# A change to a kernel

A Trainium2 kernel in Tile for eight cores. Each change is traced through the code before it is run; then its result is given, and at the end why.

## The inputs

From the reference program:

~~~python
kernel_name = 'mk_macaron_d1_jaxref_r4_17347d'
~~~

The reference program's inputs, by name, type and shape, before any split over the cores:

~~~text
L0_attn_x: bfloat16 [4, 1024, 512]
L0_attn_wq: bfloat16 [512, 512]
L0_attn_wk: bfloat16 [512, 128]
L0_attn_wv: bfloat16 [512, 128]
L0_attn_wo: bfloat16 [512, 512]
L0_attn_gq: bfloat16 [1, 4, 128]
L0_attn_gk: bfloat16 [1, 128]
L0_ffn_gate_w: bfloat16 [32, 512]
L0_ffn_bias: bfloat16 [32]
L0_ffn_w_gate: bfloat16 [32, 256, 512]
L0_ffn_w_up: bfloat16 [32, 256, 512]
L0_ffn_w_down: bfloat16 [32, 512, 256]
L0_ffn_sg: bfloat16 [256, 512]
L0_ffn_su: bfloat16 [256, 512]
L0_ffn_sd: bfloat16 [512, 256]
~~~

## The kernel

This version passes the check below.

~~~python
import numpy as np
import ml_dtypes
import concourse.bass as bass
from concourse import mybir
BF = mybir.dt.bfloat16
F32 = mybir.dt.float32
I32 = mybir.dt.int32
AF = mybir.ActivationFunctionType
OP = mybir.AluOpType
AX = mybir.AxisListType
RG = [list(range(8))]
CAP = 192
C = 48
NB = 4
FB = 2
def input_shard_spec():
    return {}
def _consts(nc):
    bf = ml_dtypes.bfloat16
    p = np.arange(128)
    d = {}
    d["ident"] = np.eye(128)
    d["lt"] = (p[:, None] < p[None, :]) * 1.0
    d["lb"] = ((p[:, None] < p[None, :]) & (p[:, None] // 16 == p[None, :] // 16)) * 1.0
    blk = np.zeros((128, NB, 32))
    for b in range(NB):
        blk[p, b, b * 8 + p // 16] = 1
    d["blk"] = blk.reshape(128, NB * 32)
    q = np.arange(32)
    own = (np.arange(NB)[:, None] * 8 + p[None, :] // 16).reshape(-1)
    d["mlt"] = (q[:, None] < own[None, :]) * 1.0
    d["meq"] = (q[:, None] == own[None, :]) * 1.0
    r = np.arange(8)
    rm = np.broadcast_to((r[None, None, :, None] < r[:, None, None, None]) * 1.0, (8, 32, 8, 32))
    d["rmask"] = rm.reshape(8, 32, 256)
    k = np.arange(128)
    cm = np.where(k[None, :, None] <= (r[:, None, None] * 16 + np.arange(16)[None, None, :]), 0.0, -1e30)
    d["cmask"] = np.concatenate([np.full_like(cm, -1e30), cm], 2)
    pos = np.arange(1024, dtype=np.float32)[:, None]
    ang = np.power(np.float32(2500.0), -np.arange(64, dtype=np.float32)[None, :] / np.float32(64))
    rad = (pos * ang).astype(np.float32)
    d["rope"] = np.concatenate([np.cos(rad), np.sin(rad)], 1).reshape(8, 8, 16, 128)
    d["c128"] = np.concatenate([d.pop(n) for n in ("ident", "lt", "lb", "blk")], 1)
    d["c32"] = np.concatenate([d.pop(n) for n in ("mlt", "meq")], 1)
    out = {}
    for n, a in d.items():
        out[n] = nc.inline_tensor(np.ascontiguousarray(a).astype(bf), name="cst_" + n)
    return out
SHARE = {"og0": "x1", "og1": "pt", "og2": "kvg0", "og3": "kvg1", "yr01": "n_w0", "yr23": "n_w1", "x2a": "n_w2", "x2b": "n_w3", "x3": "xb",
         "ys0": "send0", "ys1": "send1", "ys2": "send2", "ys3": "send3"}
class K:
    def __init__(self, tc, ins, outs, pools):
        self.tc, self.nc, self.ins, self.outs = tc, tc.nc, ins, outs
        self.w, self.s, self.ps = pools
        self.ev = 0
        self.turn = self.turn_t = 0
        self.tab = None
    def T(self, shape, dt, name, **kw):
        return self.w.tile(shape, dt, name=name, tag=SHARE.get(name, name), **kw)
    def pbig(self, shape, dt=F32, tag="big"):
        return self.ps.tile(shape, dt, name="p" + tag, tag=tag, bufs={"big": 3, "acc": 2, "q": 2, "tp": 1}[tag])
    def pany(self, shape, dt=F32):
        self.turn += 1
        return self.pbig(shape, dt, ("big", "acc", "big", "acc", "big")[self.turn % 5])
    def pq(self, shape, dt=F32):
        return self.pbig(shape, dt, "q")
    def ptr(self, shape, dt=BF):
        self.turn_t += 1
        return self.pbig(shape, dt, ("tp", "q", "q")[self.turn_t % 3])
    def evac(self, out, in_, eng=None):
        nc = self.nc
        if eng is None:
            self.ev += 1
            eng = "v" if self.ev % 2 else "s"
        if eng == "v":
            nc.vector.tensor_copy(out=out, in_=in_)
        else:
            nc.scalar.activation(out, in_, AF.Copy)
    def bcast(self, out, in_, eng):
        eng.dma_start(out=out, in_=in_)
    def load(self):
        nc, ins = self.nc, self.ins
        nc.scalar.preload_act_table_set("natural_log_exp_and_others")
        pid = nc.partition_id()
        self.pid = pid
        cst = _consts(nc)
        ld = nc.sync.dma_start
        xv = ins["L0_attn_x"][:].rearrange("b (k r i) d -> r b k i d", k=8, r=8)
        self.xb = self.T([128, NB, 512], BF, "xb")
        for b in range(NB):
            ld(out=self.xb[:, b, :], in_=xv[bass.ds(pid, 1), b].rearrange("o k i d -> (o k) i d"))
        c128 = self.T([128, 512], BF, "c128")
        c32 = self.T([32, 1024], BF, "c32")
        rmask = self.T([32, 256], BF, "rmask")
        self.gw = self.T([32, 512], BF, "gw")
        ld(out=c128[:], in_=cst["c128"][:])
        ld(out=self.gw[:], in_=ins["L0_ffn_gate_w"][:])
        ld(out=c32[:], in_=cst["c32"][:])
        ld(out=rmask[:], in_=cst["rmask"][bass.ds(pid, 1)].rearrange("o q f -> (o q) f"))
        self.c = {"ident": c128[:, 0:128], "lt": c128[:, 128:256], "lb": c128[:, 256:384], "blk": c128[:, 384:512],
                  "mlt": c32[:, 0:512], "meq": c32[:, 512:1024], "rmask": rmask[:]}
        bias = self.T([128, 32], BF, "bias")
        nc.gpsimd.dma_start(out=bias[:], in_=ins["L0_ffn_bias"][:].unsqueeze(0).to_broadcast([128, 32]))
        g = self.T([128, 5, 128], BF, "gains")
        nc.gpsimd.dma_start(out=g[:, 0:4], in_=ins["L0_attn_gq"][:].to_broadcast([128, 4, 128]))
        nc.gpsimd.dma_start(out=g[:, 4], in_=ins["L0_attn_gk"][:].to_broadcast([128, 128]))
        ones = self.T([128, 128], BF, "ones")
        nc.gpsimd.memset(ones[:], 1.0)
        self.c["ones"] = ones[:]
        iota = self.T([128, 4, C, 8], BF, "iota")
        nc.gpsimd.iota(iota[:], pattern=[[0, 4], [1, C], [0, 8]], base=-128, channel_multiplier=0,
                       allow_small_or_imprecise_dtypes=True)
        self.iota = iota
        self.expo = {e: self.T([128, 8], F32, f"expo{i}") for i, e in enumerate((-0.5,))}
        for e, t in self.expo.items():
            nc.gpsimd.memset(t[:], e)
        bp = self.T([128, 4, 8], BF, "biasp")
        nc.gpsimd.tensor_copy(out=bp[:], in_=bias[:].rearrange("p (s l) -> p l s", l=4))
        self.bias = bp[:].rearrange("p l s -> p (l s)")
        self.n_sg = self.T([128, 2, 512], BF, "n_sg")
        self.n_su = self.T([128, 2, 512], BF, "n_su")
        self.n_sd = self.T([128, 4, 256], BF, "n_sd")
        ld(out=self.n_sg[:], in_=ins["L0_ffn_sg"][:].rearrange("(m p) h -> p m h", p=128))
        ld(out=self.n_su[:], in_=ins["L0_ffn_su"][:].rearrange("(m p) h -> p m h", p=128))
        ld(out=self.n_sd[:], in_=ins["L0_ffn_sd"][:].rearrange("(m p) h -> p m h", p=128))
        self.n_w = []
        for el in range(4):
            e = pid * 4 + el
            nw = self.T([128, 3, 1024], BF, f"n_w{el}")
            self.n_w.append([nw[:, 0].rearrange("p (m h) -> p m h", m=2), nw[:, 1].rearrange("p (m h) -> p m h", m=2),
                             nw[:, 2].rearrange("p (m h) -> p m h", m=4)])
            for t, n in zip(self.n_w[el], ("w_gate", "w_up", "w_down")):
                ld(out=t, in_=ins["L0_ffn_" + n][bass.ds(e, 1)].rearrange("o (m p) h -> p (o m) h", p=128))
        cmask = self.T([128, 32], BF, "cmask")
        rope = self.T([128, 128], BF, "rope")
        self.wq = self.T([128, 4, 512], BF, "wq")
        self.wkv = self.T([128, 4, 256], BF, "wkv")
        self.wo = self.T([128, 4, 512], BF, "wo")
        ld(out=rope[:], in_=cst["rope"][:].rearrange("k r i d -> r k i d")[bass.ds(pid, 1)].rearrange("o k i d -> (o k) i d"))
        ld(out=self.wkv[:, :, 0:128], in_=ins["L0_attn_wk"][:].rearrange("(c p) o -> p c o", p=128))
        ld(out=self.wkv[:, :, 128:256], in_=ins["L0_attn_wv"][:].rearrange("(c p) o -> p c o", p=128))
        ld(out=self.wq[:], in_=ins["L0_attn_wq"][:].rearrange("(c p) o -> p c o", p=128))
        ld(out=self.wo[:], in_=ins["L0_attn_wo"][:].rearrange("(c p) o -> p c o", p=128))
        ld(out=cmask[:], in_=cst["cmask"][bass.ds(pid, 1)].rearrange("o k i -> (o k) i"))
        self.c["cmask"] = cmask[:]
        nc.gpsimd.tensor_scalar(out=rope[:], in0=rope[:], scalar1=128.0 ** 0.5, scalar2=None, op0=OP.mult)
        cb = rope[:, 0:64].unsqueeze(1).to_broadcast([128, 5, 64])
        sb = rope[:, 64:128].unsqueeze(1).to_broadcast([128, 5, 64])
        self.tu = self.T([128, 5, 128], BF, "tu")
        self.tv = self.T([128, 5, 128], BF, "tv")
        ge, go = g[:, :, 0:64], g[:, :, 64:128]
        nc.gpsimd.tensor_tensor(out=self.tu[:, :, 0:64], in0=ge, in1=cb, op=OP.mult)
        nc.gpsimd.tensor_tensor(out=self.tu[:, :, 64:128], in0=go, in1=cb, op=OP.mult)
        nc.gpsimd.tensor_tensor(out=self.tv[:, :, 0:64], in0=go, in1=sb, op=OP.mult)
        nc.gpsimd.tensor_scalar(out=self.tv[:, :, 0:64], in0=self.tv[:, :, 0:64], scalar1=-1.0, scalar2=None, op0=OP.mult)
        nc.gpsimd.tensor_tensor(out=self.tv[:, :, 64:128], in0=ge, in1=sb, op=OP.mult)
    def dep(self, later, earlier):
        info = mybir.DependencyInfo(mybir.DependencyClass.NoSync, mybir.DependencyReason.DATA)
        self.tc.add_manual_dep(later.ins, earlier.ins.name, info, reason="order")
    def table(self, name, after):
        t = self.nc.scalar.preload_act_table_set(name)
        self.dep(t, after)
        return t
    def prep_gate(self):
        nc = self.nc
        gwT = self.T([128, 4, 32], BF, "gwT")
        ps = self.pbig([128, 4, 32], BF, "tp")
        for c in range(4):
            nc.tensor.transpose(ps[:, c], self.gw[:, bass.ts(c, 128)], self.c["ident"][0:32, 0:32])
        self.evac(gwT[:].rearrange("p c (l s) -> p c s l", l=4), ps[:].rearrange("p c (s l) -> p c s l", l=4), "v")
        self.gwT = gwT
    def tr_up(self, dst, nat):
        ps = self.ptr([128, 4, 256])
        for c in range(4):
            for m in range(2):
                self.nc.tensor.transpose(ps[:, c, bass.ts(m, 128)], nat[:, m, bass.ts(c, 128)], self.c["ident"])
        self.evac(dst, ps[:])
    def tr_down(self, dst, nat, scale=None):
        ps = self.ptr([128, 2, 512])
        for c in range(4):
            for m in range(2):
                self.nc.tensor.transpose(ps[:, m, bass.ts(c, 128)], nat[:, c, bass.ts(m, 128)], self.c["ident"])
        if scale is None:
            self.evac(dst, ps[:])
        else:
            self.nc.scalar.activation(dst, ps[:], AF.Copy, scale=scale)
    def prep_shared(self):
        self.sgT = self.T([128, 4, 256], BF, "sgT")
        self.suT = self.T([128, 4, 256], BF, "suT")
        self.sdT = self.T([128, 2, 512], BF, "sdT")
        self.tr_up(self.sgT[:], self.n_sg)
        self.tr_up(self.suT[:], self.n_su)
        self.tr_down(self.sdT[:], self.n_sd, 0.5)
    def prep_experts(self):
        self.wgT, self.wuT, self.wdT = [], [], []
        for el in range(4):
            g = self.T([128, 4, 256], BF, f"wgT{el}")
            u = self.T([128, 4, 256], BF, f"wuT{el}")
            d = self.T([128, 2, 512], BF, f"wdT{el}")
            self.tr_up(g[:], self.n_w[el][0])
            self.tr_up(u[:], self.n_w[el][1])
            self.tr_down(d[:], self.n_w[el][2])
            self.wgT.append(g)
            self.wuT.append(u)
            self.wdT.append(d)
    def ln_pair(self, x, pair, on_act=True, bank=None):
        nc = self.nc
        h = self.T([128, 2, 512], BF, f"h{pair}")
        hT = self.T([128, 4, 2, 128], BF, f"hT{pair}")
        sm = lambda n, f: self.s.tile([128, 2, f], F32, name=n, tag=f"{n}{pair}", bufs=2)
        st, mv, rs, nb = sm("ln_st", 6), sm("ln_mv", 2), sm("ln_rs", 1), sm("ln_nb", 1)
        for j in range(2):
            xb = x[2 * pair + j]
            nc.vector.bn_stats(out=st[:, j], in_=xb)
            nc.vector.bn_aggr(out=mv[:, j], in_=st[:, j])
            self.rsqrt(rs[:, j], mv[:, j, 1:2], 1e-5, on_act)
            if j == 0:
                nc.vector.tensor_scalar(out=h[:, j], in0=xb, scalar1=mv[:, j, 0:1], scalar2=rs[:, j],
                                        op0=OP.subtract, op1=OP.mult)
            else:
                nc.vector.scalar_tensor_tensor(out=nb[:, j], in0=mv[:, j, 0:1], scalar=-1.0, in1=rs[:, j], op0=OP.mult, op1=OP.mult)
                nc.scalar.activation(h[:, j], xb, AF.Identity, bias=nb[:, j], scale=rs[:, j])
            ps = (bank or self.ptr)([128, 4, 128], BF)
            for c in range(4):
                nc.tensor.transpose(ps[:, c], h[:, j, bass.ts(c, 128)], self.c["ident"])
            self.evac(hT[:, :, j], ps[:])
        return h, hT
    def rsqrt(self, out, in_, add, on_act):
        nc = self.nc
        if on_act:
            nc.vector.tensor_scalar(out=out, in0=in_, scalar1=add, scalar2=None, op0=OP.add)
            ln = nc.scalar.activation(out, out, AF.Ln)
            if self.tab is not None:
                self.dep(ln, self.tab)
            nc.scalar.activation(out, out, AF.Exp, scale=-0.5)
        else:
            nc.gpsimd.tensor_scalar(out=out, in0=in_, scalar1=add, scalar2=None, op0=OP.add)
            nc.gpsimd.tensor_tensor(out=out, in0=out, in1=self.expo[-0.5][:, 0:out.free_size()], op=OP.pow)
    def sm(self, n, dt=F32, sh=(128, NB, 32)):
        return self.s.tile(list(sh), dt, name=n, tag=n)
    def route(self, pair, hT):
        nc = self.nc
        lg = self.pbig([128, 2, 32], F32, "q")
        for j in range(2):
            for c in range(4):
                nc.tensor.matmul(lg[:, j], lhsT=hT[:, c, j], rhs=self.gwT[:, c], start=(c == 0), stop=(c == 3))
        sh = (128, 2, 32)
        t1, sb = self.sm(f"r_t1{pair}", F32, sh), self.sm(f"r_sb{pair}", F32, sh)
        sc, sel = self.r_sc[:, 2 * pair:2 * pair + 2], self.r_sel[:, 2 * pair:2 * pair + 2]
        first = nc.scalar.activation(t1[:], lg[:], AF.Abs)
        if self.tab is not None:
            self.dep(first, self.tab)
        nc.scalar.activation(t1[:], t1[:], AF.Exp, scale=-1.0)
        nc.scalar.activation(t1[:], t1[:], AF.Ln, bias=1.0)
        nc.vector.scalar_tensor_tensor(out=sc, in0=lg[:], scalar=0.0, in1=t1[:], op0=OP.max, op1=OP.add)
        nc.vector.tensor_scalar(out=sc, in0=sc, scalar1=1e-18, scalar2=None, op0=OP.max)
        nc.scalar.activation(sc, sc, AF.Ln)
        last = nc.scalar.activation(sc, sc, AF.Exp, scale=0.5)
        nc.vector.tensor_tensor(out=sb[:], in0=sc, in1=self.bias.unsqueeze(1).to_broadcast([128, 2, 32]), op=OP.add)
        m8 = self.sm(f"r_m8{pair}", F32, (128, 2, 8))
        for j in range(2):
            nc.vector.max(out=m8[:, j], in_=sb[:, j])
        nc.vector.tensor_tensor(out=sel, in0=sb[:], in1=m8[:, :, 5:6].to_broadcast([128, 2, 32]), op=OP.is_ge)
        return last
    def kb(self, t, b):
        return t[:, b].rearrange("p (l s) -> p l s", l=4).unsqueeze(2).to_broadcast([128, 4, C, 8])
    def dispatch(self, h):
        nc, tc = self.nc, self.tc
        sel = self.r_sel
        lr = self.pbig([128, FB, 32], F32, "q")
        sf = sel[:, 0:FB].rearrange("p b e -> p (b e)")
        nc.tensor.matmul(lr[:].rearrange("p b e -> p (b e)"), lhsT=self.c["lt"], rhs=sf, start=True, stop=False)
        nc.tensor.matmul(lr[:, 1], lhsT=self.c["ones"], rhs=sel[:, 0], start=False, stop=True)
        key = self.sm("r_key", BF, (128, FB, 32))
        nc.vector.scalar_tensor_tensor(out=key[:], in0=sel[:, 0:FB], scalar=-128.0, in1=lr[:], op0=OP.mult, op1=OP.add)
        self.key = key
        self.P = []
        for b in range(FB):
            pt = self.T([128, 4, C, 8], BF, f"P{b}")
            nc.vector.tensor_tensor(out=pt[:], in0=self.iota[:], in1=self.kb(key, b), op=OP.is_equal)
            self.P.append(pt)
        sends, recvs = [], []
        for el in range(4):
            send = self.T([128, 8, 4, C], BF, f"send{el}")
            for c in range(4):
                ps = self.pany([128, C, 8])
                for b in range(FB):
                    nc.tensor.matmul(ps[:], lhsT=h[:, b, bass.ts(c, 128)], rhs=self.P[b][:, el], start=(b == 0), stop=(b == FB - 1))
                self.evac(send[:, :, c], ps[:].rearrange("p c s -> p s c"))
            sends.append(send)
            recvs.append(self.T([128, 8, 4, C], BF, f"recv{el}"))
        with tc.collective(replica_groups=RG, shared_outs=[r[:] for r in recvs], sems=4, stream="ffn") as cc:
            for s, r, sem in zip(sends, recvs, cc.sems):
                cc.remote_dma_broadcast_einops(r[:].rearrange("p r c s -> p r (c s)"), s[:].rearrange("p r c s -> p r (c s)"),
                                               remote_sem=sem, rearrange="R p S f -> S p R f")
            for r, sem in zip(recvs, cc.sems):
                cc.wait_inc(sem, 16, acquire=[r[:]])
        return recvs
    def exchange_counts(self):
        nc, tc = self.nc, self.tc
        cn = self.pbig([32, 32], F32, "q")
        for b in range(NB):
            nc.tensor.matmul(cn[:], lhsT=self.c["blk"][:, bass.ts(b, 32)], rhs=self.r_sel[:, b], start=(b == 0), stop=(b == NB - 1))
        cs = self.sm("r_cs", BF, (32, 32))
        nc.vector.tensor_copy(out=cs[:], in_=cn[:])
        call = self.T([32, 8, 32], BF, "call")
        with tc.collective(replica_groups=RG, shared_outs=[call[:]], sems=1, stream="aux") as cc:
            (r,) = cc.sems
            cc.remote_dma_broadcast_einops(call[:], cs[:], remote_sem=r, repeat="R p f -> S p R f")
            cc.wait_inc(r, 16, acquire=[call[:]])
        self.call = call
    def weights(self):
        nc = self.nc
        sel, sc, call = self.r_sel, self.r_sc, self.call
        w = self.sm("r_w")
        ws = self.sm("r_ws", F32, (128, NB))
        nc.vector.tensor_tensor(out=w[:], in0=sel[:], in1=sc[:], op=OP.mult)
        nc.vector.tensor_reduce(out=ws[:], in_=w[:], axis=AX.X, op=OP.add)
        nc.vector.tensor_scalar(out=ws[:], in0=ws[:], scalar1=1e-30, scalar2=None, op0=OP.max)
        nc.vector.reciprocal(out=ws[:], in_=ws[:])
        nc.vector.tensor_scalar(out=ws[:], in0=ws[:], scalar1=0.75, scalar2=None, op0=OP.mult)
        nc.vector.tensor_tensor(out=w[:], in0=w[:], in1=ws[:].unsqueeze(2).to_broadcast([128, NB, 32]), op=OP.mult)
        ct = self.sm("r_ct", BF, (32, 32))
        cl = self.sm("r_cl", BF, (32, 32))
        cm = self.sm("r_cm", BF, (32, 8, 32))
        with nc.allow_low_precision("counts up to 128 are exact in bf16"):
            nc.vector.tensor_reduce(out=ct[:], in_=call[:].rearrange("p r e -> p e r"), axis=AX.X, op=OP.add)
            nc.vector.tensor_tensor(out=cm[:], in0=call[:], in1=self.c["rmask"].rearrange("p (r e) -> p r e", r=8), op=OP.mult)
            nc.vector.tensor_reduce(out=cl[:], in_=cm[:].rearrange("p r e -> p e r"), axis=AX.X, op=OP.add)
        po = self.pbig([128, NB, 32], F32, "q")
        for b in range(NB):
            nc.tensor.matmul(po[:, b], lhsT=self.c["lb"], rhs=sel[:, b], start=True, stop=False)
            nc.tensor.matmul(po[:, b], lhsT=self.c["mlt"][:, bass.ts(b, 128)], rhs=ct[:], start=False, stop=False)
            nc.tensor.matmul(po[:, b], lhsT=self.c["meq"][:, bass.ts(b, 128)], rhs=cl[:], start=False, stop=True)
        wv = self.sm("r_wv", F32)
        nc.vector.scalar_tensor_tensor(out=wv[:], in0=po[:], scalar=float(CAP) - 0.5, in1=w[:], op0=OP.is_lt, op1=OP.mult)
        return wv
    def combiners(self, wv):
        nc = self.nc
        wvb = self.sm("r_wvb", BF)
        nc.vector.tensor_copy(out=wvb[:], in_=wv[:])
        CT = []
        for b in range(FB):
            pw = self.P[b]
            nc.vector.tensor_tensor(out=pw[:], in0=pw[:], in1=self.kb(wvb, b), op=OP.mult)
            ctt = self.T([128, 12, 128], BF, f"CT{b}")
            pv = pw[:].rearrange("p l (j c) s -> p l j (c s)", j=3)
            for half in range(2):
                ps = self.ptr([128, 6, 128])
                for q in range(6):
                    el, j = divmod(half * 6 + q, 3)
                    nc.tensor.transpose(ps[:, q], pv[:, el, j], self.c["ident"])
                self.evac(ctt[:, half * 6:half * 6 + 6], ps[:])
            CT.append(ctt)
        return CT
    def do_silu(self, out, in_):
        self.silu = self.nc.scalar.activation(out, in_, AF.Silu)
        self.dep(self.silu, self.tsilu)
    def shared_mm(self, hT):
        nc = self.nc
        hTf = hT[:].rearrange("p c b t -> p c (b t)")
        pg, pu = self.pany([128, 2, 256]), self.pany([128, 2, 256])
        for w, ps in ((self.sgT, pg), (self.suT, pu)):
            for m in range(2):
                for c in range(4):
                    nc.tensor.matmul(ps[:, m], lhsT=w[:, c, bass.ts(m, 128)], rhs=hTf[:, c], start=(c == 0), stop=(c == 3))
        return pg, pu
    def shared(self, pair, mm):
        nc = self.nc
        siT = self.T([128, 2, 256], BF, f"siT{pair}")
        pg, pu = mm
        sg = self.T([128, 2, 256], BF, "sg_t")
        self.do_silu(sg[:], pg[:])
        nc.vector.tensor_tensor(out=siT[:], in0=pu[:], in1=sg[:], op=OP.mult)
        nc.vector.tensor_scalar(out=siT[:], in0=siT[:], scalar1=10.0, scalar2=-10.0, op0=OP.min, op1=OP.max)
        return siT
    def experts(self, recv, mid):
        nc, tc = self.nc, self.tc
        yss = []
        pairs = [self.T([128, 2, 3, 512], BF, n) for n in ("yr01", "yr23")]
        yr = [pairs[el // 2][:, el % 2] for el in range(4)]
        for el in range(4):
            it = self.T([128, 2, 3, 16, 8], BF, "inter", bufs=2)
            for m in range(2):
                pg, pu = self.pany([128, 8, C]), self.pany([128, 8, C])
                for c in range(4):
                    nc.tensor.matmul(pg[:], lhsT=self.wgT[el][:, c, bass.ts(m, 128)], rhs=recv[el][:, :, c], start=(c == 0), stop=(c == 3))
                for c in range(4):
                    nc.tensor.matmul(pu[:], lhsT=self.wuT[el][:, c, bass.ts(m, 128)], rhs=recv[el][:, :, c], start=(c == 0), stop=(c == 3))
                sg = self.T([128, 8, C], BF, "eg_t", bufs=2)
                self.do_silu(sg[:], pg[:])
                nc.vector.tensor_tensor(out=it[:, m].rearrange("p j c s -> p s (j c)"), in0=pu[:], in1=sg[:], op=OP.mult)
            ys = self.T([128, 3, 512], BF, f"ys{el}")
            for j in range(3):
                py = self.pany([128, 512])
                for m in range(2):
                    nc.tensor.matmul(py[:], lhsT=it[:, m, j].rearrange("p c s -> p (c s)"), rhs=self.wdT[el][:, m], start=(m == 0), stop=(m == 1))
                self.evac(ys[:, j], py[:])
            yss.append(ys)
            if el in mid:
                mid[el]()
        with tc.collective(replica_groups=RG, shared_outs=yr, sems=4, stream="ffn") as cc:
            for s, r, sem in zip(yss, yr, cc.sems):
                cc.remote_dma_broadcast_einops(r.rearrange("p j f -> p (j f)"), s[:].rearrange("p j f -> p (j f)"),
                                               remote_sem=sem, rearrange="R (c S) f -> S (c R) f")
            for r, sem in zip(yr, cc.sems):
                cc.wait_inc(sem, 16, acquire=[r])
        return yr
    def combine(self, tiles, siT, CT=None, yr=None):
        nc = self.nc
        po = [self.pbig([128, 512], F32, "q") for _ in tiles]
        for b, p in zip(tiles, po):
            for m in range(2):
                nc.tensor.matmul(p[:], lhsT=siT[:, m, bass.ts(b % 2, 128)], rhs=self.sdT[:, m], start=(m == 0), stop=(yr is None and m == 1))
        if yr is not None:
            for b, p in zip(tiles, po):
                for el in range(4):
                    for j in range(3):
                        nc.tensor.matmul(p[:], lhsT=CT[b][:, 3 * el + j], rhs=yr[el][:, j], start=False, stop=(el == 3 and j == 2))
        return zip(tiles, po)
    def ffn(self, x, first, mid):
        nc = self.nc
        self.r_sc, self.r_sel = self.sm("r_sc"), self.sm("r_sel", BF)
        h, hT = {}, {}
        last = []
        h[0], hT[0] = self.ln_pair(x, 0)
        if first:
            self.prep_gate()
        last.append(self.route(0, hT[0]))
        if not first:
            mm0 = self.shared_mm(hT[0])
        recv = self.dispatch(h[0])
        h[1], hT[1] = self.ln_pair(x, 1)
        last.append(self.route(1, hT[1]))
        self.tsilu = self.table("silu_and_others", last[0])
        self.dep(self.tsilu, last[1])
        self.exchange_counts()
        if first:
            self.prep_shared()
            self.prep_experts()
        wv = self.weights()
        si1 = self.shared(1, self.shared_mm(hT[1]))
        yield from self.combine((2, 3), si1)
        if not first:
            si0 = self.shared(0, mm0)
        CT = self.combiners(wv)
        yr = self.experts(recv, mid)
        if first:
            si0 = self.shared(0, self.shared_mm(hT[0]))
            self.tab = self.table("natural_log_exp_and_others", self.silu)
        else:
            self.tab = None
        yield from self.combine((0, 1), si0, CT, yr)
    def rms_rope(self, src, n, tu, tv, out, on_act):
        nc = self.nc
        sq = self.T([128, 4, 128], F32, "rr_sq")
        ss = self.s.tile([128, 4], F32, name="rr_ss", tag="rr_ss", bufs=2)
        xs = self.T([128, 4, 128], BF, "rr_x", bufs=2)
        v = self.T([128, 4, 128], BF, "rr_v", bufs=2)
        nc.scalar.activation(sq[:, 0:n], src, AF.Square)
        nc.vector.tensor_reduce(out=ss[:, 0:n], in_=sq[:, 0:n], axis=AX.X, op=OP.add)
        self.rsqrt(ss[:, 0:n], ss[:, 0:n], 128e-6, on_act)
        nc.vector.tensor_tensor(out=xs[:, 0:n], in0=src, in1=ss[:, 0:n].unsqueeze(2).to_broadcast([128, n, 128]), op=OP.mult)
        eng = nc.vector if on_act else nc.gpsimd
        eng.tensor_tensor(out=v[:, 0:n, 0:64], in0=xs[:, 0:n, 64:128], in1=tv[:, :, 0:64], op=OP.mult)
        eng.tensor_tensor(out=v[:, 0:n, 64:128], in0=xs[:, 0:n, 0:64], in1=tv[:, :, 64:128], op=OP.mult)
        nc.vector.tensor_tensor(out=xs[:, 0:n], in0=xs[:, 0:n], in1=tu, op=OP.mult)
        nc.vector.tensor_tensor(out=out, in0=xs[:, 0:n], in1=v[:, 0:n], op=OP.add)
    def qkv(self, x, pair):
        nc, tc = self.nc, self.tc
        bank = None
        h, hT = self.ln_pair(x, pair, pair == 0, bank)
        kv = (bank or self.pq)([128, 2, 256], F32)
        for j in range(2):
            for c in range(4):
                nc.tensor.matmul(kv[:, j], lhsT=hT[:, c, j], rhs=self.wkv[:, c], start=(c == 0), stop=(c == 3))
        own = self.T([128, 2, 258], BF, f"kvo{pair}")
        nc.gpsimd.memset(own[:, :, 256:258], 1.0)
        nc.scalar.activation(own[:, :, 128:256], kv[:, :, 128:256], AF.Copy)
        self.rms_rope(kv[:, :, 0:128], 2, self.tu[:, 4:5].to_broadcast([128, 2, 128]), self.tv[:, 4:5].to_broadcast([128, 2, 128]),
                      own[:, :, 0:128], pair == 0)
        kvg = self.T([128, 8, 2, 258], BF, f"kvg{pair}")
        with tc.collective(replica_groups=RG, shared_outs=[kvg[:]], sems=1, stream="aux") as cc:
            (r,) = cc.sems
            cc.remote_dma_broadcast_einops(kvg[:].rearrange("p k b d -> p k (b d)"), own[:].rearrange("p b d -> p (b d)"), remote_sem=r,
                                           repeat="R (k i) f -> S (R i) k f", sizes={"k": 8})
            cc.wait_inc(r, 16, acquire=[kvg[:]])
        for j in range(2):
            qp = bank([128, 4, 128], F32) if bank else self.pbig([128, 4, 128], F32, "q" if j == 0 else "tp")
            for c in range(4):
                nc.tensor.matmul(qp[:], lhsT=hT[:, c, j], rhs=self.wq[:, c], start=(c == 0), stop=(c == 3))
            qq = self.T([128, 4, 128], BF, "qq", bufs=2)
            self.rms_rope(qp[:], 4, self.tu[:, 0:4], self.tv[:, 0:4], qq[:], pair == 0)
            ps = (bank or self.pq)([128, 4, 128], BF)
            for hd in range(4):
                nc.tensor.transpose(ps[:, hd], qq[:, hd], self.c["ident"])
            qt = self.T([128, 4, 128], BF, f"qT{2 * pair + j}")
            self.evac(qt[:], ps[:])
            self.qT[2 * pair + j] = qt
        return kvg
    def keys(self, b, kvg):
        ps = self.ptr([128, 8, 128])
        for kt in range(8):
            self.nc.tensor.transpose(ps[:, kt], kvg[:, kt, b % 2, 0:128], self.c["ident"])
        kb = self.T([128, 8, 128], BF, f"kb{b}")
        self.evac(kb[:], ps[:], "v")
        self.kT[b] = kb
    def scores(self, b, kts):
        nc = self.nc
        n = len(kts)
        q0 = 16 * kts[0]
        w = 128 - q0
        sps = self.pbig([128, n, 4, w])
        for i, kt in enumerate(kts):
            m = 16 * (i + 1)
            nc.tensor.matmul(sps[:, i], lhsT=self.kT[b][:, kt], rhs=self.qT[b][:, :, q0:128], start=(i == 0), stop=False)
            nc.tensor.matmul(sps[:, i, :, 0:m], lhsT=self.c["ident"],
                             rhs=self.c["cmask"][:, 32 - m:32].unsqueeze(1).to_broadcast([128, 4, m]), start=False, stop=(i == n - 1))
        e = nc.scalar.activation(self.pts[:, kts[0]:kts[0] + n, :, q0:128], sps[:], AF.Exp, scale=128.0 ** -0.5)
        self.dep(e, self.tab)
    def values(self, b, kts, kvg, acc, first, last):
        for kt in kts:
            q64 = 64 * (kt // 4)
            for hd in range(4):
                self.nc.tensor.matmul(acc[hd // 2][q64:128, hd % 2], lhsT=self.pts[:, kt, hd, q64:128], rhs=kvg[:, kt, b % 2, 128:257],
                                      start=(first and hd % 2 == 0), stop=(last and hd % 2 == 1))
    def normalise(self, b, acc):
        nc = self.nc
        rc = self.s.tile([128, 4], F32, name="o_rc", tag="o_rc", bufs=2)
        o = self.T([128, 4, 128], BF, "o", bufs=2)
        for i in range(2):
            nc.vector.reciprocal(out=rc[:, 2 * i:2 * i + 2], in_=acc[i][:, :, 128])
            nc.vector.tensor_copy(out=self.ssum[:, b, 2 * i:2 * i + 2], in_=acc[i][:, :, 128])
            nc.vector.tensor_tensor(out=o[:, 2 * i:2 * i + 2], in0=acc[i][:, :, 0:128],
                                    in1=rc[:, 2 * i:2 * i + 2].unsqueeze(2).to_broadcast([128, 2, 128]), op=OP.mult)
        return o
    def project(self, b, o, x, xout):
        nc = self.nc
        pt = self.ptr([128, 4, 128])
        for hd in range(4):
            nc.tensor.transpose(pt[:, hd], o[:, hd], self.c["ident"])
        oT = self.T([128, 4, 128], BF, "oT", bufs=2)
        self.evac(oT[:], pt[:])
        xo = self.pbig([128, 512], F32, "q")
        for hd in range(4):
            nc.tensor.matmul(xo[:], lhsT=oT[:, hd], rhs=self.wo[:, hd], start=(hd == 0), stop=(hd == 3))
        nc.vector.tensor_tensor(out=xout[b], in0=xo[:], in1=x[b], op=OP.add)
    def attention(self, order, kvg, x, xout):
        KT = ((0,), (4, 5), (6, 7), (1,), (2,), (3,))
        steps = [(b, i) for b in order for i in range(6)]
        late = []
        acc = {}
        for n in range(len(steps) + 4):
            if n < len(steps):
                b, i = steps[n]
                if i == 0 and b not in self.kT:
                    self.keys(b, kvg[b // 2])
                self.scores(b, KT[i])
                if i == 3 and n + 3 < len(steps) and steps[n + 3][0] not in self.kT:
                    self.keys(steps[n + 3][0], kvg[steps[n + 3][0] // 2])
            if n >= 2 and n - 2 < len(steps):
                b, i = steps[n - 2]
                if i == 0:
                    acc[b] = [self.pbig([128, 2, 129], F32, "acc") for _ in range(2)]
                self.values(b, KT[i], kvg[b // 2], acc[b], i == 0, i == 5)
                if i == 5:
                    late.append((n + 2, b, self.normalise(b, acc[b])))
            if late and late[0][0] <= n:
                _, b, o = late.pop(0)
                self.project(b, o, x, xout)
        for _, b, o in late:
            self.project(b, o, x, xout)
    def run(self):
        nc, tc = self.nc, self.tc
        self.load()
        self.qT, self.kT = {}, {}
        self.ssum = self.s.tile([128, NB, 4], F32, name="ssum", tag="ssum")
        self.pts = self.T([128, 8, 4, 128], BF, "pt")
        for kt, lo, hi in ((1, 0, 16), (2, 0, 32), (3, 0, 48), (6, 64, 96), (7, 64, 96)):
            nc.gpsimd.memset(self.pts[:, kt, :, lo:hi], 0.0)
        x1 = self.T([128, NB, 512], F32, "x1")
        x2p = [self.T([128, 2, 512], F32, n) for n in ("x2a", "x2b")]
        x1, x2 = [x1[:, b] for b in range(NB)], [x2p[b // 2][:, b % 2] for b in range(NB)]
        xb = [self.xb[:, b] for b in range(NB)]
        kvg = {}
        def early():
            kvg[1] = self.qkv(x1, 1)
        for b, po in self.ffn(xb, True, {1: early, 2: lambda: self.keys(2, kvg[1]), 3: lambda: self.keys(3, kvg[1])}):
            nc.vector.tensor_tensor(out=x1[b], in0=po[:], in1=xb[b], op=OP.add)
        kvg[0] = self.qkv(x1, 0)
        self.attention((2, 0, 1, 3), kvg, x1, x2)
        x3 = self.T([128, NB, 512], BF, "x3")
        out = self.outs[0][:]
        for b, po in self.ffn(x2, False, {}):
            nc.vector.tensor_tensor(out=x3[:, b], in0=po[:], in1=x2[b], op=OP.add)
            og = self.T([128, 8, 512], BF, f"og{b}")
            with tc.collective(replica_groups=RG, shared_outs=[og[:]], sems=1, stream="out") as cc:
                (r,) = cc.sems
                cc.remote_dma_broadcast_einops(og[:], x3[:, b], remote_sem=r, repeat="R (k i) f -> S (R i) k f", sizes={"k": 8})
                cc.wait_inc(r, 16, acquire=[og[:]])
            nc.sync.dma_start(out=out[b].rearrange("(k p) d -> p k d", p=128), in_=og[:])
def kernel(tc, ins, outs):
    with tc.sbuf_pool(name="w", bufs=1) as w, tc.sbuf_pool(name="s", bufs=1) as s, \
            tc.psum_pool(name="ps", bufs=4) as ps:
        K(tc, ins, outs, (w, s, ps)).run()
~~~

## The check

Each version is built for the chip and then run in the instruction-level simulator with its race detector on. The run must end, and the outputs must be finite and agree with the reference within bounds. A version can fail by a data race, a semaphore race, a deadlock, NaN or inf, wrong values, a read of memory that it has not written, or a refusal by the build. The simulator fills memory that was never written with NaN and refuses most reads of bytes that still belong to an earlier tile. Tile gives a tile its slot at its first write; tiles of one tag take their slots in the order in which the code first writes them, while other ready work may be reordered; a deadlock over slots is found when the kernel is built. The race detector takes semaphore waits and drains, with what follows from them, as order. Queue order serves between TensorE's matmuls and transposes, except in the row-tile case below; on another engine it does not order a compute instruction's write after an earlier compute instruction's read, whatever the distance. It also counts as data races, when nothing orders them, two engines on one PSUM bank and 32-partition quadrant, reads included; two matmuls from different row tiles of one tiling mode into one bank and quadrant; and two Pool instructions in which different Q7 cores both read or both write the same 16 partitions, the cores being counted from each operand's start partition. A wait on an engine's compute instruction covers its earlier compute instructions. Most reads of SBUF or PSUM bytes last written under another tensor's name are refused, padding included.

## Change 1, to the kernel above

~~~diff
--- before.py
+++ after.py
@@ -36,6 +36,7 @@
     k = np.arange(128)
     cm = np.where(k[None, :, None] <= (r[:, None, None] * 16 + np.arange(16)[None, None, :]), 0.0, -1e30)
     d["cmask"] = np.concatenate([np.full_like(cm, -1e30), cm], 2)
+    d["tok"] = (128 * (p[None, :] // 16) + 16 * r[:, None] + p[None, :] % 16)[:, :, None]
     pos = np.arange(1024, dtype=np.float32)[:, None]
     ang = np.power(np.float32(2500.0), -np.arange(64, dtype=np.float32)[None, :] / np.float32(64))
     rad = (pos * ang).astype(np.float32)
@@ -44,9 +45,9 @@
     d["c32"] = np.concatenate([d.pop(n) for n in ("mlt", "meq")], 1)
     out = {}
     for n, a in d.items():
-        out[n] = nc.inline_tensor(np.ascontiguousarray(a).astype(bf), name="cst_" + n)
+        out[n] = nc.inline_tensor(np.ascontiguousarray(a).astype(np.float32 if n == "tok" else bf), name="cst_" + n)
     return out
-SHARE = {"og0": "x1", "og1": "pt", "og2": "kvg0", "og3": "kvg1", "yr01": "n_w0", "yr23": "n_w1", "x2a": "n_w2", "x2b": "n_w3", "x3": "xb",
+SHARE = {"og0": "x1", "og1": "pt", "og2": "kvg0", "og3": "kvg1", "yr01": "n_w0", "yr23": "n_w1", "x2a": "n_w2", "f_nat": "kvg0", "f_tr": "kvg1", "g_s": "n_w0", "g_p": "n_w1", "x2b": "n_w3", "x3": "xb",
          "ys0": "send0", "ys1": "send1", "ys2": "send2", "ys3": "send3"}
 class K:
     def __init__(self, tc, ins, outs, pools):
@@ -83,7 +84,7 @@
         nc.scalar.preload_act_table_set("natural_log_exp_and_others")
         pid = nc.partition_id()
         self.pid = pid
-        cst = _consts(nc)
+        cst = self.cst = _consts(nc)
         ld = nc.sync.dma_start
         xv = ins["L0_attn_x"][:].rearrange("b (k r i) d -> r b k i d", k=8, r=8)
         self.xb = self.T([128, NB, 512], BF, "xb")
@@ -335,6 +336,60 @@
         wv = self.sm("r_wv", F32)
         nc.vector.scalar_tensor_tensor(out=wv[:], in0=po[:], scalar=float(CAP) - 0.5, in1=w[:], op0=OP.is_lt, op1=OP.mult)
         return wv
+    def flag(self, count, name):
+        nc = self.nc
+        n = count.free_size()
+        ps = self.pbig([1, n], F32, "q")
+        nc.tensor.matmul(ps[:], lhsT=self.c["ones"][:, 0:1], rhs=count, start=True, stop=True)
+        fl = self.s.tile([1, 1], I32, name=name, tag=name)
+        nc.vector.tensor_reduce(out=fl[:], in_=ps[:], axis=AX.X, op=OP.min)
+        return nc.values_load(fl[0:1, 0:1], min_val=0, max_val=128)
+    def overflow(self, wv, hT, acc, res):
+        nc, tc = self.nc, self.tc
+        ov = self.sm("r_ov")
+        nc.vector.scalar_tensor_tensor(out=ov[:, 0:FB], in0=self.key[:], scalar=C - 128.5, in1=wv[:, 0:FB], op0=OP.is_gt, op1=OP.mult)
+        nc.gpsimd.tensor_copy(out=ov[:, FB:NB], in_=wv[:, FB:NB])
+        mx = self.s.tile([128, 1], F32, name="f_mx", tag="f_mx")
+        any_ = self.s.tile([128, 1], BF, name="f_any", tag="f_any")
+        nc.vector.tensor_reduce(out=mx[:], in_=ov[:].rearrange("p b e -> p (b e)"), axis=AX.X, op=OP.max)
+        nc.vector.tensor_scalar(out=any_[:], in0=mx[:], scalar1=0.0, scalar2=None, op0=OP.is_gt)
+        left = self.flag(any_[:], "f_flag")
+        with tc.If(left > 0):
+            on = self.T([128, NB, 32], F32, "f_on")
+            nc.vector.tensor_copy(out=on[:].rearrange("p b (s l) -> p b l s", l=4), in_=ov[:].rearrange("p b (l s) -> p b l s", l=4))
+            if res is not None:
+                for b in range(NB):
+                    nc.vector.memset(acc[b], 0.0)
+            with tc.For_i(0, 32, 1) as e:
+                nat = self.T([128, 3, 1024], BF, "f_nat")
+                tr = self.T([128, 4, 1024], BF, "f_tr")
+                for i, n in enumerate(("w_gate", "w_up", "w_down")):
+                    nc.sync.dma_start(out=nat[:, i].rearrange("p (m h) -> p m h", h=512 if i < 2 else 256),
+                                      in_=self.ins["L0_ffn_" + n][bass.ds(e, 1)].rearrange("o (m p) h -> p (o m) h", p=128))
+                wg, wu = (tr[:, i].rearrange("p (c i) -> p c i", c=4) for i in range(2))
+                wd = tr[:, 2].rearrange("p (m h) -> p m h", m=2)
+                si = tr[:, 3].rearrange("p (m t) -> p m t", m=2)
+                self.tr_up(wg, nat[:, 0].rearrange("p (m h) -> p m h", m=2))
+                self.tr_up(wu, nat[:, 1].rearrange("p (m h) -> p m h", m=2))
+                self.tr_down(wd, nat[:, 2].rearrange("p (m h) -> p m h", m=4))
+                for pair in range(2):
+                    hf = hT[pair][:].rearrange("p c b t -> p c (b t)")
+                    for m in range(2):
+                        pg, pu = self.pany([128, 256]), self.pany([128, 256])
+                        for w, ps in ((wg, pg), (wu, pu)):
+                            for c in range(4):
+                                nc.tensor.matmul(ps[:], lhsT=w[:, c, bass.ts(m, 128)], rhs=hf[:, c], start=(c == 0), stop=(c == 3))
+                        nc.scalar.activation(si[:, m, 0:256], pg[:], AF.Silu)
+                        nc.vector.tensor_tensor(out=si[:, m, 256:512], in0=pu[:], in1=si[:, m, 0:256], op=OP.mult)
+                    for j in range(2):
+                        b = 2 * pair + j
+                        po = self.pany([128, 512])
+                        for m in range(2):
+                            nc.tensor.matmul(po[:], lhsT=si[:, m, 256 + 128 * j:384 + 128 * j], rhs=wd[:, m], start=(m == 0), stop=(m == 1))
+                        nc.vector.scalar_tensor_tensor(out=acc[b], in0=po[:], scalar=on[:, b, bass.ds(e, 1)], in1=acc[b], op0=OP.mult, op1=OP.add)
+            if res is not None:
+                for b in range(NB):
+                    nc.vector.tensor_tensor(out=res[b], in0=res[b], in1=acc[b], op=OP.add)
     def combiners(self, wv):
         nc = self.nc
         wvb = self.sm("r_wvb", BF)
@@ -418,7 +473,7 @@
                     for j in range(3):
                         nc.tensor.matmul(p[:], lhsT=CT[b][:, 3 * el + j], rhs=yr[el][:, j], start=False, stop=(el == 3 and j == 2))
         return zip(tiles, po)
-    def ffn(self, x, first, mid):
+    def ffn(self, x, first, mid, acc):
         nc = self.nc
         self.r_sc, self.r_sel = self.sm("r_sc"), self.sm("r_sel", BF)
         h, hT = {}, {}
@@ -439,6 +494,7 @@
             self.prep_shared()
             self.prep_experts()
         wv = self.weights()
+        self.overflow(wv, hT, acc, x if first else None)
         si1 = self.shared(1, self.shared_mm(hT[1]))
         yield from self.combine((2, 3), si1)
         if not first:
@@ -524,13 +580,13 @@
             for hd in range(4):
                 self.nc.tensor.matmul(acc[hd // 2][q64:128, hd % 2], lhsT=self.pts[:, kt, hd, q64:128], rhs=kvg[:, kt, b % 2, 128:257],
                                       start=(first and hd % 2 == 0), stop=(last and hd % 2 == 1))
-    def normalise(self, b, acc):
+    def normalise(self, pos, acc):
         nc = self.nc
         rc = self.s.tile([128, 4], F32, name="o_rc", tag="o_rc", bufs=2)
         o = self.T([128, 4, 128], BF, "o", bufs=2)
         for i in range(2):
             nc.vector.reciprocal(out=rc[:, 2 * i:2 * i + 2], in_=acc[i][:, :, 128])
-            nc.vector.tensor_copy(out=self.ssum[:, b, 2 * i:2 * i + 2], in_=acc[i][:, :, 128])
+            nc.vector.tensor_copy(out=self.ssum[:, pos, 2 * i:2 * i + 2], in_=acc[i][:, :, 128])
             nc.vector.tensor_tensor(out=o[:, 2 * i:2 * i + 2], in0=acc[i][:, :, 0:128],
                                     in1=rc[:, 2 * i:2 * i + 2].unsqueeze(2).to_broadcast([128, 2, 128]), op=OP.mult)
         return o
@@ -564,12 +620,56 @@
                     acc[b] = [self.pbig([128, 2, 129], F32, "acc") for _ in range(2)]
                 self.values(b, KT[i], kvg[b // 2], acc[b], i == 0, i == 5)
                 if i == 5:
-                    late.append((n + 2, b, self.normalise(b, acc[b])))
+                    late.append((n + 2, b, self.normalise(order.index(b), acc[b])))
             if late and late[0][0] <= n:
                 _, b, o = late.pop(0)
                 self.project(b, o, x, xout)
+                if b == order[2]:
+                    self.guard(0, order[:3], kvg, x, xout)
         for _, b, o in late:
             self.project(b, o, x, xout)
+        self.guard(3, order[3:], kvg, x, xout)
+    def guard(self, pos, batches, kvg, x, xout):
+        nc, tc = self.nc, self.tc
+        n = len(batches)
+        lo, ok = self.s.tile([128, n, 4], F32, name="g_lo", tag=f"g_lo{n}"), self.s.tile([128, n, 4], BF, name="g_ok", tag=f"g_ok{n}")
+        ss = self.ssum[:, pos:pos + n]
+        nc.vector.tensor_scalar(out=lo[:], in0=ss, scalar1=1e-30, scalar2=None, op0=OP.is_ge)
+        nc.vector.scalar_tensor_tensor(out=ok[:], in0=ss, scalar=1e30, in1=lo[:], op0=OP.is_le, op1=OP.mult)
+        good = self.flag(ok[:].rearrange("p n h -> p (n h)"), f"g_flag{n}")
+        with tc.If(good < 128):
+            sp = self.T([128, 3072], BF, "g_s")
+            pp = self.T([128, 2, 1024], BF, "g_p")
+            sc, pr = sp[:, 0:2048].bitcast(F32), sp[:, 2048:3072]
+            mask, pT = pp[:, 0], pp[:, 1].rearrange("p (k q) -> p k q", k=8)
+            tok = self.s.tile([128, 1], F32, name="g_tok", tag="g_tok")
+            nc.sync.dma_start(out=tok[:], in_=self.cst["tok"][bass.ds(self.pid, 1)].rearrange("o p f -> (o p) f"))
+            nc.gpsimd.iota(sc, pattern=[[1, 1024]], base=0, channel_multiplier=0, allow_small_or_imprecise_dtypes=True)
+            nc.vector.tensor_scalar(out=mask, in0=sc, scalar1=tok[:], scalar2=-1e30, op0=OP.is_gt, op1=OP.mult)
+            st = self.s.tile([128, 2], F32, name="g_st", tag="g_st")
+            for b in batches:
+                o = self.T([128, 4, 128], BF, "o", bufs=2)
+                for hd in range(4):
+                    for half in range(2):
+                        ps = self.pbig([128, 512])
+                        nc.tensor.matmul(ps[:], lhsT=self.qT[b][:, hd], rhs=self.kT[b][:, 4 * half:4 * half + 4].rearrange("p k t -> p (k t)"),
+                                         start=True, stop=True)
+                        nc.vector.scalar_tensor_tensor(out=sc[:, bass.ts(half, 512)], in0=ps[:], scalar=128.0 ** -0.5,
+                                                       in1=mask[:, bass.ts(half, 512)], op0=OP.mult, op1=OP.add)
+                    nc.vector.tensor_reduce(out=st[:, 0:1], in_=sc, axis=AX.X, op=OP.max)
+                    nc.vector.tensor_scalar(out=st[:, 0:1], in0=st[:, 0:1], scalar1=-1.0, scalar2=None, op0=OP.mult)
+                    nc.scalar.activation(pr, sc, AF.Exp, bias=st[:, 0:1])
+                    nc.vector.tensor_reduce(out=st[:, 1:2], in_=pr, axis=AX.X, op=OP.add)
+                    nc.vector.reciprocal(out=st[:, 1:2], in_=st[:, 1:2])
+                    pt = self.ptr([128, 8, 128])
+                    for kt in range(8):
+                        nc.tensor.transpose(pt[:, kt], pr[:, bass.ts(kt, 128)], self.c["ident"])
+                    nc.vector.tensor_copy(out=pT, in_=pt[:])
+                    po = self.pbig([128, 128], F32, "acc")
+                    for kt in range(8):
+                        nc.tensor.matmul(po[:], lhsT=pT[:, kt], rhs=kvg[b // 2][:, kt, b % 2, 128:256], start=(kt == 0), stop=(kt == 7))
+                    nc.vector.tensor_scalar(out=o[:, hd], in0=po[:], scalar1=st[:, 1:2], scalar2=None, op0=OP.mult)
+                self.project(b, o, x, xout)
     def run(self):
         nc, tc = self.nc, self.tc
         self.load()
@@ -585,13 +685,13 @@
         kvg = {}
         def early():
             kvg[1] = self.qkv(x1, 1)
-        for b, po in self.ffn(xb, True, {1: early, 2: lambda: self.keys(2, kvg[1]), 3: lambda: self.keys(3, kvg[1])}):
+        for b, po in self.ffn(xb, True, {1: early, 2: lambda: self.keys(2, kvg[1]), 3: lambda: self.keys(3, kvg[1])}, x1):
             nc.vector.tensor_tensor(out=x1[b], in0=po[:], in1=xb[b], op=OP.add)
         kvg[0] = self.qkv(x1, 0)
         self.attention((2, 0, 1, 3), kvg, x1, x2)
         x3 = self.T([128, NB, 512], BF, "x3")
         out = self.outs[0][:]
-        for b, po in self.ffn(x2, False, {}):
+        for b, po in self.ffn(x2, False, {}, x2):
             nc.vector.tensor_tensor(out=x3[:, b], in0=po[:], in1=x2[b], op=OP.add)
             og = self.T([128, 8, 512], BF, f"og{b}")
             with tc.collective(replica_groups=RG, shared_outs=[og[:]], sems=1, stream="out") as cc:
~~~

### Trace

1. Hunks in order.
 - `_consts`: adds fp32 constant `tok`, [8,128,1].
 - `SHARE`: `f_nat`→kvg0, `f_tr`→kvg1, `g_s`→n_w0, `g_p`→n_w1, all bufs=1.
 - `load`: keeps `self.cst`.
 - `flag`: one "q" bank, an I32 [1,1] tile, `values_load`.
 - `overflow`: an `If` holding a `For_i` over 32 experts; PSUM by `pany` and `ptr`; writes `acc`, `res`.
 - `ffn`: new `acc` argument, calls `overflow` after `weights`.
 - `normalise`: indexes `ssum` by position.
 - `attention`: calls `guard` after projecting `order[2]`, and at the end.
 - `guard`: an `If` using PSUM tags "big", "acc", "tp"/"q", and SBUF tags "o", "oT", g_*.
 - `run`: passes x1 and x2 as `acc`.

2. Sizes of shared tiles. kvg is 8·2·258·2 = 8256 B; `f_nat` is 3·1024·2 = 6144 B and `f_tr` 8192 B, so both fit. n_w is 6144 B; `g_s` is 3072·2 = 6144 B and `g_p` 4096 B. No tag grows. The new small tiles (`f_on` 512 B, `r_ov` 512 B, flags) add little.

3. SBUF tag order. kvg1: `f_tr`, kvg1, `f_tr`, og3. kvg0: `f_nat`, kvg0, `f_nat`, og2. The first `f_tr` is written before `early` writes kvg1; the second after attention has finished with kvg1. n_w0: weights, yr01, `g_s` twice, yr01. The `combine((0, 1), ...)` that reads yr01 precedes attention. No cycle there.

4. `flag` operands. `ones[:, 0:1]` and `count` are both bf16, 128 partitions, output [1,n] in PSUM. The VectorE min reads one PSUM input and writes SBUF. For `overflow` n=1; for `guard` n = 12 or 4. A sum of 128 in every column means all good, matching `good < 128`. Legal.

5. `ssum` by position: order (2,0,1,3) gives positions 0..3. `guard(0, order[:3])` reads `ssum[:, 0:3]`, written by the normalise calls of b=2, 0, 1. `guard(3, order[3:])` reads position 3. All are written before they are read.

6. Does `overflow` starve PSUM? Between the dispatch and the `If` in the first ffn no `pany` tile stays open. In the second ffn `mm0 = self.shared_mm(hT[0])` is held until `self.shared(0, mm0)`, after the `If`. Counting `turn`: the first ffn makes 16 (dispatch) + 12 (loop body: 8 gate/up + 4 `po`) + 2 + 28 (experts, 7 each) + 2 = 60. So mm0 takes turns 61 and 62: index 1 = "acc", index 2 = "big". Left over are one "acc" and two "big". Dispatch runs to 78.

7. The loop body of the second ffn takes turns 79 to 90. Its gate/up pairs are 79 big/80 big, 81 acc/82 big, 85 big/86 acc, 87 big/88 acc; `po` takes 83 acc, 84 big, 89 big, 90 big. No pair needs more than two "big" or one "acc", so the remaining slots suffice even with mm0 held. `ptr` uses "tp" and "q", whose tiles are evacuated at once. This suspicion ends without a fault.

8. Values of `overflow`. In the first ffn x1 is zeroed inside the `If`, accumulated, then added to xb; later x1 is fully overwritten. In the second, x2 is accumulated directly. `on` reorders (l s) to (s l), giving expert index e = 4s + l, consistent with `e = pid * 4 + el`. Consistent.

9. Where does the first `guard` stand in the attention pipeline? `steps` has 24 entries: b=2 at 0–5, b=0 at 6–11, b=1 at 12–17, b=3 at 18–23. Values lag by two: step n−2.
 - b=2 ends at n=7, so late is 9; b=0 at n=13, late 15; b=1 at n=19, late 21.
 - At n=20, step 18 is (3, i=0): `acc[b] = [self.pbig([128, 2, 129], F32, "acc") for _ in range(2)]`, and `values` writes both halves. "acc" has bufs 2, so both slots now belong to acc[3].
 - At n=21: `scores(3, KT[3])`, `values(3, KT[1])`, then b=1 is popped, `project` is traced, and `b == order[2]` calls `guard(0, ...)`.

10. Inside that guard, `po = self.pbig([128, 128], F32, "acc")` is first written by the value matmuls. Can an "acc" slot be free? acc[3] is last read in `normalise` for b=3, traced at n=25, after values of steps 20–23. All of that is traced after the guard. acc[3] was first written at n=20, so it holds both slots when the guard's `po` needs one.

11. Could the rest of batch 3 be reordered ahead of the guard so that acc[3] is released? Values of steps 22 and 23 read `pts` written by `scores(3, (2,))` and `scores(3, (3,))` at n=22 and 23. These allocate `sps = self.pbig([128, n, 4, w])`, tag "big". The guard's own `ps = self.pbig([128, 512])` tiles are also "big", 3 batches × 4 heads × 2 halves = 24 of them, coded earlier. First writes within one tag keep code order, so `sps` of steps 22 and 23 follows all 24. The later ones of the 24 come after the first head's `po`. Moreover an `If` body is scheduled as one unit, with nothing outside interleaved.

12. The cycle: guard's `po` waits for acc[3]'s release; the release waits for normalise(3); that waits for values 22 and 23; those wait for scores 22 and 23; those wait for "big" tiles inside the guard, which wait on the `If` to complete. Whether `good < 128` holds at run time does not matter, since slots are assigned at build.

13. The second guard, `guard(3, ...)`, runs after all normalise calls; both "acc" slots are free. Its "o" tiles (bufs 2) also have room, since `project` has used the earlier ones. No fault there.

14. Ranking: the slot cycle of steps 9–12 holds on every schedule and is met at build, before any race or value could appear. Forecast: a deadlock over the "acc" slots, found when the kernel is built.

Verdict before the run: it deadlocks (chance of passing: 6 in 100).

### Result

The version deadlocked.

~~~text
concourse.bass_interp.DeadlockException: Deadlock detected!
Tile pacc_1655 (needed by I-1625, BassTileConditionalBlock from kernel.py::640) is waiting for a slot of tag 'acc' of pool 'ps' (bufs=2); all of that tag's slots are held by pacc_1572, pacc_1573.
If the tiles on a line above must be live at the same time, raise bufs= for their tag or give some of them another tag.
Core 0, ins I-2048, InstMatmult from kernel.py::572 deadlocked waiting for instruction I-2007, InstMatmult from kernel.py::655 to start in instruction I-2048
Core 0, ins I-2049, InstMatmult from kernel.py::573 deadlocked waiting for instruction I-2048, InstMatmult from kernel.py::572 to start in instruction I-2049
Core 0, ins I-2049, InstMatmult from kernel.py::573 deadlocked waiting for instruction I-2007, InstMatmult from kernel.py::655 to start in instruction I-2049
Core 0, ins I-2050, InstActivation from kernel.py::575 deadlocked waiting for instruction I-2048, InstMatmult from kernel.py::572 to complete in instruction I-2050
Core 0, ins I-2050, InstActivation from kernel.py::575 deadlocked waiting for instruction I-2049, InstMatmult from kernel.py::573 to complete in instruction I-2050
Core 0, ins I-2050, InstActivation from kernel.py::575 deadlocked waiting for instruction I-2007, InstMatmult from kernel.py::655 to start in instruction I-2050
Core 0, ins I-2060, InstMatmult from kernel.py::572 deadlocked waiting for instruction I-2048, InstMatmult from kernel.py::572 to start in instruction I-2060
Core 0, ins I-2061, InstMatmult from kernel.py::573 deadlocked waiting for instruction I-2060, InstMatmult from kernel.py::572 to start in instruction I-2061
Core 0, ins I-2062, InstActivation from kernel.py::575 deadlocked waiting for instruction I-2060, InstMatmult fro
~~~

## Trying a fix

Steps 9 to 12 found this fault: `pacc_1655` is the `po` of the guard, needed by the block I-1625, and `pacc_1572` with `pacc_1573` are batch 3's accumulators. The repair takes `po` from tag "q", which holds nothing across steps, so the guard keeps its place.

~~~diff
--- before.py
+++ after.py
@@ -666,5 +666,5 @@
                         nc.tensor.transpose(pt[:, kt], pr[:, bass.ts(kt, 128)], self.c["ident"])
                     nc.vector.tensor_copy(out=pT, in_=pt[:])
-                    po = self.pbig([128, 128], F32, "acc")
+                    po = self.pbig([128, 128], F32, "q")
                     for kt in range(8):
                         nc.tensor.matmul(po[:], lhsT=pT[:, kt], rhs=kvg[b // 2][:, kt, b % 2, 128:256], start=(kt == 0), stop=(kt == 7))
~~~

The guard now needs no "acc" slot, so batch 3 may keep both. A "q" slot is one bank and `po` takes 512 bytes of it. Within one head of the guard, at most one `pt` and one `po` want the two "q" slots, and each ends at a VectorE operation coded next to its matmuls. The PSUM total is unchanged. What remains is a second fault in the conditional blocks or in the last FFN, hidden until now because the build stopped here. Chance of passing: 80 in 100.

The patched version deadlocked.

~~~text
concourse.bass_interp.DeadlockException: Deadlock detected!
Tile pbig_2601 (needed by I-2551, BassTileConditionalBlock from kernel.py::357) is waiting for a slot of tag 'big' of pool 'ps' (bufs=3); only 1 of that tag's slots is held (by pbig_2322), but this control-flow block can't start until as many are free as its body uses.
If the tiles on a line above must be live at the same time, raise bufs= for their tag or give some of them another tag.
Core 0, ins I-2667, InstMatmult from kernel.py::421 deadlocked waiting for instruction I-2651, InstMatmult from kernel.py::381 to start in instruction I-2667
Core 0, ins I-2668, InstMatmult from kernel.py::421 deadlocked waiting for instruction I-2667, InstMatmult from kernel.py::421 to start in instruction I-2668
[cut]
~~~

### A second try, on top of the first

The first cause held: the message names "acc" no more, and a second deadlock that it hid now shows. `pbig_2601` is wanted by the block of I-2551, which may start only when as many "big" slots are free as its body uses. That body is `overflow` in the second FFN; turns 79 and 80 are a "big" pair, and all three are used over its pairs. One is held by `pbig_2322`, likely `pu` of `mm0`, turn 62. `mm0` is released by `self.shared(0, mm0)`, coded after the `If` and, through `sg_t`, behind `si1`, whose own matmuls take later "big" tiles. Its `pg` also holds one of two "acc" slots. The change set this off by placing the `If` between. A repair can end both tiles first; moving the call before `overflow` keeps the body and all slot counts. The message is cut; this rests on its first line.

~~~diff
--- before.py
+++ after.py
@@ -495,9 +495,9 @@
             self.prep_experts()
         wv = self.weights()
+        if not first:
+            si0 = self.shared(0, mm0)
         self.overflow(wv, hT, acc, x if first else None)
         si1 = self.shared(1, self.shared_mm(hT[1]))
         yield from self.combine((2, 3), si1)
-        if not first:
-            si0 = self.shared(0, mm0)
         CT = self.combiners(wv)
         yr = self.experts(recv, mid)
~~~

Both tiles of `mm0` now end before the block, and the dispatch tiles end at their evacuations, so three "big" and two "acc" slots can be free at its start. `tsilu` is already set and waits only for the two routes, which need neither tag. `sg_t` keeps one slot with its two uses swapped, and `siT0` has its own tag. Values stay the same. The risk is a race or wrong value that only a finished build can show. Chance of passing: 82 in 100.

The patched version passed the check.

The run confirms both halves together: the guard's `po` in "q", and `mm0` read before `overflow`. The second half alone was not run, and nothing ran on a chip. The patch cures the fault with the change kept. It gives up holding `mm0` across the block and couples `po` to the "q" slots. "later "big" tiles" is one tile: turn 91 is "acc", turn 92 "big".

## Why change 1 failed

The rule for the guard comes from Tile, which gives tiles of one tag their slots at build in the order of first writes, and which schedules an `If` as a discrete unit. The block cannot be passed over by the code that would release batch 3's pair, and the branch need not be taken. Before the change no block stood in the pipeline, so only short-lived tiles came between that pair's first write and `normalise`.

The run of the first try showed a second rule: for a tag like "big" here, whose tiles in the body are all first written there, a control-flow block can start only when as many slots are free as its body uses. The body of `overflow` uses three "big" slots over its turns, though no pair takes more than two. One tile held across the block is therefore enough to stop it. Before the change `mm0` could stay open there, because the plain code behind it took slots one by one. Reading `mm0` first leaves the block nothing to wait for that is coded after it.

On a chip. The build stops while the instructions are being ordered, so no program exists and nothing reaches a chip.

The trace in hindsight. The forecast of a deadlock over "acc" was right, and steps 9, 10 and 12 decided it. The recounts hold: 60 turns in the first ffn, `mm0` at turns 61 and 62, loop turns 79 to 90, and 24 guard score tiles.

Step 7 is wrong in its conclusion. Its turns and pairs are right, but it asked how many slots any pair needs at once, and closed the suspicion with "the remaining slots suffice even with mm0 held". The run of the first try refuted that: the block asks at its start for all the "big" slots its body uses, and one was held. The trace had found the right tile and dropped it by the wrong measure. The patched version kept `pany` in the loop and the guard's `ps` in "big" and passed, so neither had to change its tag once `mm0` ended before the block.

To carry over. When an `If` block is placed among open tiles, list for each tag of which the block uses only tiles that it first writes itself which tiles are already held at that point, and check that as many slots are free as its whole body uses, not only as one pair needs, without any code traced after the block.
